# A change to a kernel

A Trainium2 kernel in raw Bass. Each change is traced through the code before it is run; then its result is given, and at the end why.

## The inputs

The reference program's inputs, by name, type and shape:

~~~text
x: float32 [4, 256, 256]
ctx_1024: float32 [4, 256, 128]
L0_attn_q_kernel: float32 [256, 2048]
L0_attn_k_kernel: float32 [256, 512]
L0_attn_v_kernel: float32 [256, 512]
L0_attn_out_kernel: float32 [2048, 256]
L0_xattn_Wq: float32 [128, 128]
L0_xattn_bq: float32 [128]
L0_xattn_Wk: float32 [128, 128]
L0_xattn_bk: float32 [128]
L0_ffn_shared_w1: float32 [2, 256, 176]
L0_ffn_shared_b1: float32 [2, 176]
L0_ffn_shared_w2: float32 [2, 176, 256]
L0_ffn_shared_b2: float32 [2, 256]
L0_ffn_routed_w1: float32 [16, 256, 176]
L0_ffn_routed_b1: float32 [16, 176]
L0_ffn_routed_w2: float32 [16, 176, 256]
L0_ffn_routed_b2: float32 [16, 256]
L0_ffn_centroids: float32 [16, 256]
L0_ffn_bias: float32 [16]
~~~

## The kernel

This version passes the check below. Parts that the changes do not touch are left out, as marked.

~~~python
from contextlib import ExitStack
import numpy as np
import concourse.bass as bass
from concourse import mybir
F32 = mybir.dt.float32
F32R = mybir.dt.float32r
ALU = mybir.AluOpType
ACT = mybir.ActivationFunctionType
AX = mybir.AxisListType
P = 128
B, T, C = 4, 256, 256
KC = C // P
TT = T // P
NT = B * TT
H, HK, D = 16, 4, 128
G = H // HK
W = 128
SCALE = float(1.0 / np.sqrt(D))
MASKED = -1e30
CX = 128
NS, NR, KR, FF = 2, 16, 4, 176
NE = NS + NR
F = NE * FF
NC = -(-F // P)
LAST = F - (NC - 1) * P
GB = 16
EPS = 1e-5
THETA = 10000.0
# ... lines 29 to 49 stand in the diff
    return NROPE * b + ROPES.index(s) + 1
def split_count(b, s):
    return NSPLIT * b + SPLITS.index(s) + 1
def head_count(b, h):
    return H * b + h + 1 + AHEAD
# ... lines 55 to 70 left out
def decoder_layer(nc, x, ctx_in, wq, wk, wv, wo, xwq, xbq, xwk, xbk, sw1, sb1, sw2, sb2,
                  rw1, rb1, rw2, rb2, cent, gbias, cos_c, sin_c, mask_c, ident_c, out, gates_d):
    es = ExitStack()
    with es:
        def sb(name, shape, dt=F32, where=es):
            return where.enter_context(nc.sbuf_tensor(name, shape, dt))
        def sem(name):
            return es.enter_context(nc.semaphore(name))
        bank = [es.enter_context(nc.psum_tensor(f"bank{i}", [P, HALF], F32)) for i in range(8)]
        proj_bank, score_bank, prob_bank = bank[0:2], bank[2:4], bank[4:6]
# ... lines 81 to 86 stand in the diff
        ln_std = sb("ln_std", [P, NT])
        ln_rstd = sb("ln_rstd", [P, NT])
        att = ExitStack()
        stage = sb("stage", [P, 4, 1024], F32, att)
        wq_hi = sb("wq_hi", [P, KC, H * D], F32R, att)
        wq_lo = sb("wq_lo", [P, KC, H * D], F32R, att)
        wk_hi = sb("wk_hi", [P, KC, HK * D], F32R, att)
        wk_lo = sb("wk_lo", [P, KC, HK * D], F32R, att)
        wv_hi = sb("wv_hi", [P, KC, HK * D], F32R, att)
        wv_lo = sb("wv_lo", [P, KC, HK * D], F32R, att)
        wo_hi = sb("wo_hi", [P, H, C], F32R, att)
        wo_lo = sb("wo_lo", [P, H, C], F32R, att)
# ... lines 99 to 112 left out
        top = sb("top", [P, 2, 2], F32, att)
        ntop = sb("ntop", [P, 2, 2], F32, att)
        probs = sb("probs", [P, RING, 3 * W], F32, att)
# ... lines 116 to 121 stand in the diff
        oT_lo = sb("oT_lo", [P, 2, HALF], F32R, att)
        att.close()
# ... lines 124 to 141 stand in the diff
        x2T = sb("x2T", [P, KC, N])
        x2T_hi = sb("x2T_hi", [P, KC, N], F32R)
        x2T_lo = sb("x2T_lo", [P, KC, N], F32R)
# ... lines 145 to 170 left out
        ld_ident, ld_tables, ld_res = sem("ld_ident"), sem("ld_tables"), sem("ld_res")
        ld_xb = sem("ld_xb")
        ld_stage = [sem(f"ld_stage{i}") for i in range(4)]
        w_hi, w_lo = sem("w_hi"), sem("w_lo")
        projected, emptied = sem("projected"), sem("emptied")
        swap_done, rope_mul, rope_add = sem("swap_done"), sem("rope_mul"), sem("rope_add")
        split_hi = sem("split_hi")
        scored, score_read, top_done = sem("scored"), sem("score_read"), sem("top_done")
        exp_done, rsum_done, norm_done = sem("exp_done"), sem("rsum_done"), sem("norm_done")
        turned, pT_hi_done, pT_done = sem("turned"), sem("pT_hi_done"), sem("pT_done")
        pv_done, oT_hi_done, oT_done = sem("pv_done"), sem("oT_hi_done"), sem("oT_done")
        attn_done, res_done = sem("attn_done"), sem("res_done")
        ld_ctx, ld_w1, ld_w2, ld_small = sem("ld_ctx"), sem("ld_w1"), sem("ld_w2"), sem("ld_small")
# ... lines 184 to 194 left out
        wq_v = wq.rearrange("(k p) n -> p k n", p=P)
        wk_v = wk.rearrange("(k p) n -> p k n", p=P)
        wv_v = wv.rearrange("(k p) n -> p k n", p=P)
        wo_v = wo.rearrange("(h p) n -> p h n", p=P)
        ctx_v = ctx_in.rearrange("b (t p) c -> p (b t) c", p=P)
# ... lines 200 to 210 stand in the diff
        @block.sync
        def _(sp):
            sp.dma_start(ident[:], ident_c).then_inc(ld_ident, 16)
            sp.dma_start(xb[:], x[0].rearrange("(t p) c -> p t c", p=P)).then_inc(ld_xb, 16)
            for n in range(4):
                sp.dma_start(stage_view(n), PIECES[n][0]).then_inc(ld_stage[n % 4], 16)
                if n == 0:
# ... lines 218 to 223 stand in the diff
            sp.dma_start(res[:], x_tiles).then_inc(ld_res, 16)
# ... lines 225 to 231 stand in the diff
            for k in range(KC):
                sp.dma_start(w1_v[:, k, 0:NS], s1[:, k]).then_inc(ld_w1, 16)
                sp.dma_start(w1_v[:, k, NS:NE], r1[:, k]).then_inc(ld_w1, 16)
# ... lines 235 to 241 left out
            sp.dma_start(w2_raw[0:part, full, :], s2[full * P:SF]).then_inc(ld_w2, 16)
            sp.dma_start(w2_raw[part:P, full, :], r2[0:first]).then_inc(ld_w2, 16)
            sp.dma_start(w2_raw[:, full + 1:NC - 1, :],
# ... lines 245 to 255 stand in the diff
            sp.dma_start(b2_rows[NR:NR + NS, :], sb2).then_inc(ld_small, 16)
            sp.wait_ge(dve, place("dve", "b1 cleared"))
            s_b, r_b = sb1.rearrange("e f -> (e f)"), rb1.rearrange("e f -> (e f)")
# ... lines 259 to 288 left out
            sp.wait_ge(stored, 16 * NT)
        @block.tensor
        def _(e):
# ... lines 292 to 295 left out
            def slot(b, s):
                n, kind, j = SLOTS.index(s), s[0], int(s[1])
                o = proj_bank[n % 2]
                if not (isinstance(b, int) and b == 0 and n < 2):
                    e.wait_ge(emptied, slot_count(b, s) - 2)
                if kind == "x":
                    e.wait_ge(ld_xb, 16 * (b + 1))
# ... lines 303 to 316 stand in the diff
                            f = slice((2 * j + a) * D, (2 * j + a + 1) * D)
                            mm = three(o[:, a * T:(a + 1) * T], wh[:, k, f], wl[:, k, f],
                                       xT_hi[:, k, :], xT_lo[:, k, :], k == 0, k == KC - 1)
                mm.then_inc(projected, 1)
            def score(b, h):
                s = h // 2
                e.wait_ge(rope_add, rope_count(b, f"q{s}"))
                e.wait_ge(score_read, head_count(b, h - 2))
                q = queryT[:, s % 4, h % 2, :]
                o = score_bank[h % 2]
                nc.tensor.matmul(o[:, 0:W], q[:, 0:W], keyT[:, h // G, 0:W], start=True, stop=True)
# ... lines 328 to 333 stand in the diff
                    mm = nc.tensor.transpose(prob_bank[h % 2][:, k * W:(k + 1) * W],
# ... lines 335 to 343 stand in the diff
                for kind in kinds:
                    t = 0 if kind < 2 else 1
                    mm = three(pv_bank[:], v_hi[:, t, f], v_lo[:, t, f],
                               pT_hi[:, g % 2, kind, :, :].rearrange("p a q -> p (a q)"),
                               pT_lo[:, g % 2, kind, :, :].rearrange("p a q -> p (a q)"),
                               kind == kinds[0], kind == kinds[-1])
                mm.then_inc(pv_done, 1)
# ... lines 351 to 357 stand in the diff
                    mm = three(attn_bank[:, blk * C:(blk + 1) * C], oT_hi[:, blk, q], oT_lo[:, blk, q],
                               wo_hi[:, G * g + a, :], wo_lo[:, G * g + a, :],
                               g == 0 and blk == 0 and a == 0, g == HK - 1 and a == G - 1,
# ... lines 361 to 389 stand in the diff
                n[0] += 1
# ... lines 391 to 427 stand in the diff
                    for t in range(TT):
                        mm = nc.tensor.transpose(bank[b][:, k * T + t * P:k * T + (t + 1) * P],
                                                 x1[:, TT * b + t, k * P:(k + 1) * P], ident[:])
                step(mm, f"x1T {b}")
            for b in range(B):
                after("act", f"x1T {b}"), after("act", f"attT {b}")
                for t in range(TT):
                    for k in range(KC):
                        mm = nc.tensor.matmul(bank[4 + b][:, t * T:(t + 1) * T], x1T[:, b, k, t * P:(t + 1) * P],
# ... lines 437 to 443 left out
            mm = nc.tensor.transpose(bank[0][:, 64:64 + NC], b1_rows[:], ident[0:NC, 0:NC])
# ... lines 445 to 515 left out
        def _(e):
            def piece(n):
                e.wait_ge(ld_stage[n % 4], 16 * (n // 4 + 1))
                nc.scalar.copy(PIECES[n][1], stage_view(n)).then_inc(w_hi, 1)
            def slot(b, s):
                n, kind, j = SLOTS.index(s), s[0], int(s[1])
                o = proj_bank[n % 2]
                e.wait_ge(projected, slot_count(b, s))
                if kind == "x":
                    nc.scalar.copy(xT_hi[:, j, :], o[:, 0:T]).then_inc(split_hi, 1)
                elif kind == "v":
                    nc.scalar.copy(v_hi[:, j, :], o[:]).then_inc(split_hi, 1)
                else:
                    r = ROPES.index(s)
                    if not (isinstance(b, int) and b == 0 and r < 2):
                        e.wait_ge(rope_mul, rope_count(b, s) - 2)
                    half = D // 2
                    nc.scalar.copy(swapped[0:half, r % 2, :], o[half:D, :])
                    nc.scalar.copy(swapped[half:D, r % 2, :], o[0:half, :]).then_inc(swap_done, 1)
            def softmax_exp(b, h):
                u, w = h % 2, h % RING
                e.wait_ge(top_done, head_count(b, h))
                e.wait_ge(norm_done, head_count(b, h - RING))
                nc.scalar.activation(probs[:, w, 0:W], scores[:, u, 0:W], ACT.Exp, bias=ntop[:, u, 0:1],
                                     scale=SCALE, accum_out=psums[:, w, 0:1])
                nc.scalar.activation(probs[:, w, W:3 * W], scores[:, u, W:3 * W], ACT.Exp, bias=ntop[:, u, 1:2],
                                     scale=SCALE, accum_out=psums[:, w, 1:2]).then_inc(exp_done, 1)
            def probs_hi(b, h):
                e.wait_ge(turned, head_count(b, h))
                nc.scalar.copy(pT_hi[:, (h // G) % 2, :, h % G, :],
                               prob_bank[h % 2][:, 0:3 * W].rearrange("p (k q) -> p k q", k=3)).then_inc(pT_hi_done, 1)
# ... lines 547 to 581 stand in the diff
                n[0] += 1
                ins.then_inc(act, 1)
            def after(name):
# ... lines 585 to 607 stand in the diff
                after(f"x1T {b}")
                step(nc.scalar.copy(x1T[:, b, :, :].rearrange("p k r -> p (k r)"), bank[b][:]), f"x1T {b}")
# ... lines 610 to 619 left out
            def split_w1(c, par, n=P):
                nc.scalar.copy(w1_hi[:, par, :, 0:n], w1_raw[:, :, bass.ds(c * P, n)]).then_inc(w1_hi_done, 1)
            def split_w2(c, par, n=P):
                nc.scalar.copy(w2_hi[0:n, par, :], w2_raw[0:n, bass.ds(c, 1), :].rearrange("p a c -> p (a c)")).then_inc(w2_hi_done, 1)
            def relu(c, par, h, n=P):
                e.wait_ge(z_done, 2 * c + h + 1)
                e.sem_inc(act_passed, 1)
                nc.scalar.activation(hid[0:n, par, h * HALF:(h + 1) * HALF], bank[2 * par + h][0:n, :], ACT.Relu,
                                     bias=b1_cols[0:n, bass.ds(c, 1)]).then_inc(relu_done, 1)
# ... lines 629 to 657 left out
        def _(e):
            low = lambda o, full, hi: nc.vector.tensor_tensor(o, full, hi.bitcast(F32), ALU.subtract)
            def piece(n):
                e.wait_ge(w_hi, n + 1)
                low(PIECES[n][2], stage_view(n), PIECES[n][1]).then_inc(w_lo, 1)
            def slot(b, s):
                n, kind, j = SLOTS.index(s), s[0], int(s[1])
                o = proj_bank[n % 2]
                if kind in "xv":
                    e.wait_ge(split_hi, split_count(b, s))
                    if kind == "x":
                        low(xT_lo[:, j, :], o[:, 0:T], xT_hi[:, j, :]).then_inc(emptied, 1)
                    else:
# ... lines 671 to 676 stand in the diff
                nc.vector.tensor_tensor(by_cos[:, r % 2, :], o[:], cos_t[:], ALU.mult).then_inc(emptied, 1)
                nc.vector.tensor_tensor(by_sin[:, r % 2, :], swapped[:, r % 2, :], sin_t[:], ALU.mult).then_inc(rope_mul, 1)
            def mask_and_top(b, h):
                u = h % 2
                e.wait_ge(scored, H * b + h + 1)
                e.wait_ge(exp_done, head_count(b, h - 2))
                e.sem_inc(dve_passed, 1)
                o = score_bank[u]
                nc.vector.tensor_tensor_reduce(scores[:, u, 0:W], o[:, 0:W], mask[:, W:2 * W], 1.0, NEVER,
                                               ALU.add, ALU.max, top[:, u, 0:1])
                nc.vector.tensor_tensor_reduce(scores[:, u, W:3 * W], o[:, W:3 * W], mask[:], 1.0, NEVER,
                                               ALU.add, ALU.max, top[:, u, 1:2]).then_inc(score_read, 1)
                e.wait_ge(score_read, head_count(b, h))
                nc.vector.tensor_scalar(ntop[:, u, :], top[:, u, :], -SCALE, None, ALU.mult).then_inc(top_done, 1)
            def recip(b, h):
                e.wait_ge(exp_done, head_count(b, h))
                nc.vector.reciprocal(rsums[:, h % RING, :], psums[:, h % RING, :]).then_inc(rsum_done, 1)
            def probs_lo(b, h):
                e.wait_ge(pT_hi_done, head_count(b, h))
                g = (h // G) % 2
                low(pT_lo[:, g, :, h % G, :], prob_bank[h % 2][:, 0:3 * W].rearrange("p (k q) -> p k q", k=3),
                    pT_hi[:, g, :, h % G, :]).then_inc(pT_done, 1)
# ... lines 699 to 742 stand in the diff
                n[0] += 1
                ins.then_inc(dve, 1)
            def after(name):
                e.wait_ge(pe, place("pe", name))
            def after_act(name):
# ... lines 748 to 753 stand in the diff
                settle()
                for t in tiles:
# ... lines 756 to 760 left out
            def ln_apply(dst, src, which, tiles, tag):
# ... lines 762 to 765 left out
                for t in tiles:
                    step(nc.vector.tensor_scalar(dst[:, t, :], src[:, t, :], ln_mv[:, t, 0:1], ln_rstd[:, t:t + 1],
                                                 ALU.subtract, ALU.mult), f"x{which} {t}")
# ... lines 769 to 791 stand in the diff
                tiles = slice(TT * b, TT * (b + 1))
                step(nc.vector.tensor_tensor(res[:, tiles, :], bank[4 + b][:].rearrange("p (t c) -> p t c", t=TT),
# ... lines 794 to 872 left out
        def _(e):
            def slot(b, s):
                if s[0] not in "kq":
                    return
                r, j = ROPES.index(s), int(s[1])
                o = keyT[:, 2 * j:2 * j + 2, :] if s[0] == "k" else queryT[:, j % 4, :, :]
                e.wait_ge(rope_mul, rope_count(b, s))
                nc.gpsimd.tensor_tensor(o.rearrange("p a t -> p (a t)"), by_cos[:, r % 2, :], by_sin[:, r % 2, :],
                                        ALU.add).then_inc(rope_add, 1)
            def normalise(b, h):
                u = h % RING
                e.wait_ge(rsum_done, head_count(b, h))
                e.wait_ge(turned, head_count(b, h - RING))
                e.sem_inc(pool_passed, 1)
# ... lines 887 to 908 stand in the diff
                                        w1_hi[:, par, :, 0:n].bitcast(F32), ALU.subtract).then_inc(w1_done, 1)
            def low_w2(c, par, n=P):
# ... lines 911 to 915 left out
            with e.Fori(0, (NC - 3) // 2) as cc:
                for par in range(2):
                    low_w1(2 * cc + par + 2, par)
# ... lines 919 to 933 stand in the diff
       "gates", "gatesT", "yT 0", "yT 1"]
    + [n for q in range(2) for n in [f"yres {u}" for u in range(2 * q, 2 * q + 2)] + [f"{w} 3 {t}" for w in ("stats", "aggr") for t in range(4 * q, 4 * q + 4)] + [f"var 3 {q}"]]
# ... lines 936 to 941 left out
def kernel(**inputs):
# ... lines 943 to 948 left out
    for name, a in [(n, inputs[n]) for n in _INS] + list(consts.items()):
        a = np.ascontiguousarray(a)
        arrays[f"in_{name}"] = a
        args.append(nc.dram_tensor(f"in_{name}", a.shape, mybir.dt.from_np(a.dtype), kind="ExternalInput").ap())
# ... lines 953 to 957 left out
~~~

## The check

Each version is built for the chip and then run in the instruction-level simulator with its race detector on. The run must end, and the outputs must be finite and agree with the reference within bounds. A version can fail by a data race, a semaphore race, a deadlock, NaN or inf, wrong values, a read of memory that it has not written, or a refusal by the build. The simulator fills memory that was never written with NaN and refuses most reads of bytes that still belong to an earlier tile. The race detector takes semaphore waits and drains, with what follows from them, as order. Queue order serves between TensorE's matmuls and transposes, except in the row-tile case below; on another engine it does not order a compute instruction's write after an earlier compute instruction's read, whatever the distance. It also counts as data races, when nothing orders them, two engines on one PSUM bank and 32-partition quadrant, reads included; two matmuls from different row tiles of one tiling mode into one bank and quadrant; and two Pool instructions in which different Q7 cores both read or both write the same 16 partitions, the cores being counted from each operand's start partition. A wait on an engine's compute instruction covers its earlier compute instructions. Most reads of SBUF or PSUM bytes last written under another tensor's name are refused, padding included.

## Change 1, to the kernel above

~~~diff
--- before.py
+++ after.py
@@ -29,21 +29,60 @@
 N = B * T
 HALF = 512
 NEVER = -3e38
-SLOTS = ["x0", "x1", "k0", "k1", "q0", "q1", "v0", "v1", "q2", "q3", "q4", "q5", "q6", "q7"]
+SLOT_AT = {"x0": -6, "x1": -6, "k0": -4, "q0": -3, "q1": -2.25, "q2": -1.5, "q3": 0.75, "q4": 2.25, "k1": 3.5,
+           "q5": 4.25, "v0": 6, "v1": 6.75, "q6": 7.75, "q7": 8.5}
+SLOTS = sorted(SLOT_AT, key=lambda s: SLOT_AT[s])
 NSLOT = len(SLOTS)
 ROPES = [s for s in SLOTS if s[0] in "kq"]
 NROPE = len(ROPES)
 SPLITS = [s for s in SLOTS if s[0] in "xv"]
 NSPLIT = len(SPLITS)
-STEP_SLOTS = {0: ["q2"], 2: ["q3"], 4: ["q4"], 6: ["q5"], 8: ["q6"], 10: ["q7"]}
-NEXT_SLOTS = {12: ["x0"], 13: ["x1"], 16: ["k0"], 17: ["k1"], 18: ["q0"], 19: ["q1"], 21: ["v0"], 22: ["v1"]}
-LAG = 3
-STEPS = H + LAG + 4
-RING = 4
+WINDOW = -6
+RING = 2
 AHEAD = RING
-def due(i, lag):
-    g, rest = divmod(i - lag, G)
-    return g if rest == 0 and 0 <= g < HK else None
+WORK_AT = {
+    "pe": {"slot": 0, "score": 0, "turn": 3.5, "values0": 8.25, "values1": 9.5, "out0": 10.5, "out1": 13},
+    "act": {"slot": 0, "exp": 1, "probs_hi": 3, "heads_hi0": 7.75, "heads_hi1": 9},
+    "dve": {"slot": 0, "top": -0.5, "recip": 1, "probs_lo": 3.25, "heads_lo0": 8, "heads_lo1": 9.25,
+            "residual": 24.5},
+    "pool": {"slot": 0, "normalise": 0.25},
+}
+PIECE_NAMES = ["k", "q0", "q1", "q2", "v", "q3", "o0", "o1", "o2", "o3"]
+PIECE_AT = dict(zip(PIECE_NAMES, (-5.9, -5.0, -3.1, 0.5, 2.5, 5.0, 6.0, 7.0, 8.0, 9.0)))
+ONCE_AT = {
+    "pe": {"ctx turned": -5.5, "ctx projected": -3.5, "energy 0": -1.2, "energy 1": -1.1, "energy 2": -0.4,
+           "energy 3": -0.3, "attT 0": 1.2, "attT 1": 1.4, "attT 2": 2.1, "attT 3": 2.3},
+    "act": {"ctx turned": -4.9, "ctx projected": -3, "e_exp 0": -0.2, "e_exp 1": -0.1, "e_exp 2": 0.6,
+            "e_exp 3": 0.7, "attT 0": 1.6, "attT 1": 1.8, "attT 2": 2.5, "attT 3": 2.8},
+    "dve": {"ctx turned": -4.9, "ctx projected": -3, "e_top 0": -0.8, "e_top 1": -0.7, "e_top 2": -0.1,
+            "e_top 3": 0.1, "e_norm 0": 0.8, "e_norm 1": 0.9, "e_norm 2": 1.5, "e_norm 3": 1.6},
+    "pool": {},
+}
+def window_order(engine):
+    events = []
+    for work, lag in WORK_AT[engine].items():
+        if work == "slot":
+            events += [(SLOT_AT[s] + lag, work, s) for s in SLOTS if engine != "pool" or s in ROPES]
+        elif work == "residual":
+            events.append((lag, work, 0))
+        elif work[-1] in "01":
+            events += [(G * g + lag, work, g) for g in range(HK)]
+        else:
+            events += [(h + lag, work, h) for h in range(H)]
+    turns = [(WINDOW + (at - WINDOW) % H, int((at - WINDOW) // H), work, of) for at, work, of in events]
+    assert all(window in (0, 1) for _, window, _, _ in turns), engine
+    turns += [(at, "once", name, 0) for name, at in ONCE_AT[engine].items()]
+    if engine in ("act", "dve"):
+        turns += [(at, "once", "piece", PIECE_NAMES.index(name)) for name, at in PIECE_AT.items()]
+    return [(window, work, of) for _, window, work, of in sorted(turns, key=lambda e: e[0])]
+def take_turn(engine, b, windows, doers):
+    for window, work, of in window_order(engine):
+        if window not in windows:
+            continue
+        if window == "once":
+            doers["once"](work, of)
+        else:
+            doers[work](b - window, of)
 def slot_count(b, s):
     return NSLOT * b + SLOTS.index(s) + 1
 def rope_count(b, s):
@@ -81,6 +120,7 @@
         pv_bank, attn_bank = bank[6], bank[7]
         ident = sb("ident", [P, P])
         res = sb("res", [P, NT, C])
+        attT = sb("attT", [P, B, KC, T])
         ln_stats = sb("ln_stats", [P, NT, 6])
         ln_mv = sb("ln_mv", [P, NT, 2])
         ln_var = sb("ln_var", [P, NT])
@@ -116,6 +156,19 @@
         psums = sb("psums", [P, RING, 2], F32, att)
         rsums = sb("rsums", [P, RING, 2], F32, att)
         nprobs = sb("nprobs", [P, RING, 3 * W], F32, att)
+        cross = ExitStack()
+        ctx_sb = sb("ctx_sb", [P, NT, CX], F32, cross)
+        xw = sb("xw", [P, 2, CX], F32, cross)
+        xb_cols = sb("xb_cols", [P, 2], F32, cross)
+        ctxT = sb("ctxT", [P, N], F32, cross)
+        xwT = sb("xwT", [P, 2, D], F32, cross)
+        xqT = sb("xqT", [P, N], F32, cross)
+        xkT = sb("xkT", [P, N], F32, cross)
+        e_ntop = sb("e_ntop", [P, B, 2], F32, cross)
+        e_exp = sb("e_exp", [P, B, 2, T], F32, cross)
+        e_sum = sb("e_sum", [P, B, 2], F32, cross)
+        e_rsum = sb("e_rsum", [P, B, 2], F32, cross)
+        cross.close()
         pT_hi = sb("pT_hi", [P, 2, 3, G, W], F32R, att)
         pT_lo = sb("pT_lo", [P, 2, 3, G, W], F32R, att)
         oT_hi = sb("oT_hi", [P, 2, HALF], F32R, att)
@@ -124,18 +177,6 @@
         w1_raw = sb("w1_raw", [P, KC, F])
         w2_raw = sb("w2_raw", [P, NC, C])
         assert KC * F + NC * C <= 4096 + 2 * KC * (H + 2 * HK) * D
-        ctx_sb = sb("ctx_sb", [P, NT, CX])
-        xw = sb("xw", [P, 2, CX])
-        xb_cols = sb("xb_cols", [P, 2])
-        ctxT = sb("ctxT", [P, N])
-        xwT = sb("xwT", [P, 2, D])
-        xqT = sb("xqT", [P, N])
-        xkT = sb("xkT", [P, N])
-        e_ntop = sb("e_ntop", [P, B, 2])
-        e_exp = sb("e_exp", [P, B, 2, T])
-        e_sum = sb("e_sum", [P, B, 2])
-        e_rsum = sb("e_rsum", [P, B, 2])
-        attT = sb("attT", [P, B, KC, T])
         x1 = sb("x1", [P, NT, C])
         x1T = sb("x1T", [P, B, KC, T])
         x2 = sb("x2", [P, NT, C])
@@ -200,11 +241,14 @@
         out_v = out.rearrange("b (t p) c -> p (b t) c", p=P)
         def heads4(t, j):
             return t[:, :, j * HALF:(j + 1) * HALF]
-        PIECES = [(wk_v, wk_hi[:], wk_lo[:], KC), (wv_v, wv_hi[:], wv_lo[:], KC)]
-        PIECES += [(heads4(wq_v, j), heads4(wq_hi, j), heads4(wq_lo, j), KC) for j in range(4)]
-        PIECES += [(wo_v[:, 4 * j:4 * j + 4, :], wo_hi[:, 4 * j:4 * j + 4, :],
-                    wo_lo[:, 4 * j:4 * j + 4, :], 4) for j in range(4)]
-        K_PIECE, V_PIECE, Q_PIECE, O_PIECE = 0, 1, 2, 6
+        by_name = {"k": (wk_v, wk_hi[:], wk_lo[:], KC), "v": (wv_v, wv_hi[:], wv_lo[:], KC)}
+        for j in range(4):
+            by_name[f"q{j}"] = (heads4(wq_v, j), heads4(wq_hi, j), heads4(wq_lo, j), KC)
+            by_name[f"o{j}"] = (wo_v[:, 4 * j:4 * j + 4, :], wo_hi[:, 4 * j:4 * j + 4, :],
+                                wo_lo[:, 4 * j:4 * j + 4, :], 4)
+        PIECES = [by_name[name] for name in PIECE_NAMES]
+        def piece_count(name):
+            return PIECE_NAMES.index(name) + 1
         def stage_view(n):
             return stage[:, n % 4, :].rearrange("p (k n) -> p k n", k=PIECES[n][3])
         block = es.enter_context(nc.Block())
@@ -218,6 +262,12 @@
                     sp.dma_start(cos_t[:], cos_c).then_inc(ld_tables, 16)
                     sp.dma_start(sin_t[:], sin_c).then_inc(ld_tables, 16)
                     sp.dma_start(mask[:], mask_c).then_inc(ld_tables, 16)
+                    sp.dma_start(xw[:, 0, :], xwq).then_inc(ld_ctx, 16)
+                    sp.dma_start(xw[:, 1, :], xwk).then_inc(ld_ctx, 16)
+                    sp.dma_start(xb_cols[:, 0:1], xbq.rearrange("(d a) -> d a", a=1)).then_inc(ld_ctx, 16)
+                    sp.dma_start(xb_cols[:, 1:2], xbk.rearrange("(d a) -> d a", a=1)).then_inc(ld_ctx, 16)
+                if n == 1:
+                    sp.dma_start(ctx_sb[:], ctx_v).then_inc(ld_ctx, 16)
             for n in range(4, len(PIECES)):
                 sp.wait_ge(w_lo, n - 3)
                 sp.dma_start(stage_view(n), PIECES[n][0]).then_inc(ld_stage[n % 4], 16)
@@ -225,7 +275,7 @@
             with sp.Fori(0, B - 1) as b:
                 sp.wait_ge(projected, slot_count(b, "x1"))
                 sp.dma_start(xb[:], x[bass.ds(b + 1, 1)].rearrange("a (t p) c -> p (a t) c", p=P)).then_inc(ld_xb, 16)
-            sp.wait_ge(projected, slot_count(B - 1, "q7"))
+            sp.wait_ge(projected, slot_count(B - 1, SLOTS[-1]))
             s1 = sw1.rearrange("e (k p) f -> p k e f", p=P)
             r1 = rw1.rearrange("e (k p) f -> p k e f", p=P)
             w1_v = w1_raw[:].rearrange("p k (e f) -> p k e f", f=FF)
@@ -245,11 +295,6 @@
                          r2[first:first + mid * P].rearrange("(n p) c -> p n c", p=P)).then_inc(ld_w2, 16)
             sp.dma_start(w2_raw[0:LAST, NC - 1, :], r2[first + mid * P:NR * FF]).then_inc(ld_w2, 16)
             sp.wait_ge(res_done, B + 1)
-            sp.dma_start(ctx_sb[:], ctx_v).then_inc(ld_ctx, 16)
-            sp.dma_start(xw[:, 0, :], xwq).then_inc(ld_ctx, 16)
-            sp.dma_start(xw[:, 1, :], xwk).then_inc(ld_ctx, 16)
-            sp.dma_start(xb_cols[:, 0:1], xbq.rearrange("(d a) -> d a", a=1)).then_inc(ld_ctx, 16)
-            sp.dma_start(xb_cols[:, 1:2], xbk.rearrange("(d a) -> d a", a=1)).then_inc(ld_ctx, 16)
             sp.dma_start(cent_sb[:], cent).then_inc(ld_small, 16)
             sp.dma_start(gbias_sb[:], gbias.rearrange("(a n) -> a n", a=1).broadcast_to((P, NR))).then_inc(ld_small, 16)
             sp.dma_start(b2_rows[0:NR, :], rb2).then_inc(ld_small, 16)
@@ -303,14 +348,14 @@
                     for t in range(TT):
                         mm = nc.tensor.transpose(o[:, t * P:(t + 1) * P], xb[:, t, j * P:(j + 1) * P], ident[:])
                 elif kind == "v":
-                    e.wait_ge(w_lo, V_PIECE + 1)
+                    e.wait_ge(w_lo, piece_count("v"))
                     for k in range(KC):
                         tok = slice(j * P, (j + 1) * P)
                         mm = three(o[:], xT_hi[:, k, tok], xT_lo[:, k, tok], wv_hi[:, k, :], wv_lo[:, k, :],
                                    k == 0, k == KC - 1)
                 else:
                     wh, wl = (wk_hi, wk_lo) if kind == "k" else (wq_hi, wq_lo)
-                    e.wait_ge(w_lo, K_PIECE + 1 if kind == "k" else Q_PIECE + j // 2 + 1)
+                    e.wait_ge(w_lo, piece_count("k" if kind == "k" else f"q{j // 2}"))
                     e.wait_ge(emptied, slot_count(b, "x1"))
                     for a in range(2):
                         for k in range(KC):
@@ -328,6 +373,8 @@
                 nc.tensor.matmul(o[:, W:3 * W], q[:, W:2 * W], keyT[:, h // G, :],
                                  start=True, stop=True).then_inc(scored, 1)
             def turn(b, h):
+                if isinstance(b, int) and b == 0 and h == 0:
+                    after("act", "attT 3")
                 e.wait_ge(norm_done, head_count(b, h))
                 e.wait_ge(pT_done, head_count(b, h - 2))
                 for k in range(3):
@@ -335,9 +382,8 @@
                                              nprobs[:, h % RING, k * W:(k + 1) * W], ident[:])
                 mm.then_inc(turned, 1)
             def values(b, g, blk):
-                if blk == 0:
-                    e.wait_ge(pT_done, head_count(b, G * g + G - 1))
-                    e.wait_ge(emptied, slot_count(b, "v1"))
+                e.wait_ge(pT_done, head_count(b, G * g + G - 1))
+                e.wait_ge(emptied, slot_count(b, "v1"))
                 e.wait_ge(oT_done, pv_count(b, g, blk) - 1)
                 f = slice(g * D, (g + 1) * D)
                 kinds = [0] if blk == 0 else [1, 2]
@@ -351,7 +397,7 @@
             def project_out(b, g, blk):
                 if g == 0 and blk == 0:
                     e.wait_ge(res_done, b + 1)
-                e.wait_ge(w_lo, O_PIECE + g + 1)
+                e.wait_ge(w_lo, piece_count(f"o{g}"))
                 e.wait_ge(oT_done, pv_count(b, g, blk))
                 for a in range(G):
                     q = slice(a * W, (a + 1) * W)
@@ -361,29 +407,6 @@
                                skip_group_check=True)
                 if g == HK - 1 and blk == 1:
                     mm.then_inc(attn_done, 1)
-            def batch(b, more):
-                for i in range(STEPS):
-                    if i < H:
-                        score(b, i)
-                    for s in STEP_SLOTS.get(i, []):
-                        slot(b, s)
-                    if more:
-                        for s in NEXT_SLOTS.get(i, []):
-                            slot(b + 1, s)
-                    if LAG <= i < H + LAG:
-                        turn(b, i - LAG)
-                    for blk in range(2):
-                        if (g := due(i, LAG + 4 + blk)) is not None:
-                            values(b, g, blk)
-                    for blk in range(2):
-                        if (g := due(i, LAG + 6 + blk)) is not None:
-                            project_out(b, g, blk)
-            e.wait_ge(ld_ident, 16)
-            for s in SLOTS[:8]:
-                slot(0, s)
-            with e.Fori(0, B - 1) as b:
-                batch(b, True)
-            batch(B - 1, False)
             n = [0]
             def step(mm, name):
                 assert ORDER["pe"][n[0]] == name, (ORDER["pe"][n[0]], name)
@@ -391,37 +414,48 @@
                 mm.then_inc(pe, 1)
             def after(engine, name):
                 e.wait_ge({'act': act, 'dve': dve}[engine], place(engine, name))
-            e.wait_ge(ld_ctx, 16 * 5)
+            def once(work, of):
+                if work == "ctx turned":
+                    e.wait_ge(ld_ctx, 16 * 5)
+                    for a in range(2):
+                        mm = nc.tensor.transpose(bank[3][:, a * D:(a + 1) * D], xw[:, a, :], ident[:])
+                    step(mm, "xwT")
+                    for h in range(2):
+                        for t in range(4):
+                            mm = nc.tensor.transpose(bank[6 + h][:, t * P:(t + 1) * P], ctx_sb[:, 4 * h + t, :], ident[:])
+                        step(mm, f"ctxT {h}")
+                elif work == "ctx projected":
+                    after("act", "ctxT 0"), after("dve", "ctxT 1")
+                    for a in range(2):
+                        for h in range(2):
+                            mm = nc.tensor.matmul(bank[4 + 2 * a + h][:], xwT[:, a, :], ctxT[:, h * HALF:(h + 1) * HALF],
+                                                  start=True, stop=True)
+                            step(mm, f"xp {a} {h}")
+                elif work[:-2] == "energy":
+                    c = int(work[-1])
+                    after("act", "xqT 1"), after("dve", "xkT 1")
+                    for t in range(TT):
+                        r = slice(c * T + t * P, c * T + (t + 1) * P)
+                        mm = nc.tensor.matmul(bank[4 + c][:, t * T:(t + 1) * T], xqT[:, r],
+                                              xkT[:, c * T:(c + 1) * T], start=True, stop=True)
+                    step(mm, work)
+                else:
+                    c = int(work[-1])
+                    after("dve", f"e_norm {c}")
+                    for k in range(KC):
+                        for t in range(TT):
+                            mm = nc.tensor.transpose(bank[4 + c][:, k * T + t * P:k * T + (t + 1) * P],
+                                                     e_exp[:, c, t, k * P:(k + 1) * P], ident[:])
+                    step(mm, work)
+            doers = {"slot": slot, "score": score, "turn": turn, "once": once,
+                     "values0": lambda b, g: values(b, g, 0), "values1": lambda b, g: values(b, g, 1),
+                     "out0": lambda b, g: project_out(b, g, 0), "out1": lambda b, g: project_out(b, g, 1)}
+            e.wait_ge(ld_ident, 16)
+            take_turn("pe", 0, (0, "once"), doers)
+            with e.Fori(1, B) as b:
+                take_turn("pe", b, (0, 1), doers)
+            take_turn("pe", B, (1,), doers)
             e.wait_ge(res_done, B + 1)
-            for h in range(2):
-                for t in range(4):
-                    mm = nc.tensor.transpose(bank[2 + h][:, t * P:(t + 1) * P], ctx_sb[:, 4 * h + t, :], ident[:])
-                step(mm, f"ctxT {h}")
-            for a in range(2):
-                mm = nc.tensor.transpose(bank[0][:, a * D:(a + 1) * D], xw[:, a, :], ident[:])
-            step(mm, "xwT")
-            after("act", "ctxT 0"), after("act", "xwT"), after("dve", "ctxT 1")
-            for a in range(2):
-                for h in range(2):
-                    o = bank[[0, 1, 4, 5][2 * a + h]]
-                    mm = nc.tensor.matmul(o[:], xwT[:, a, :], ctxT[:, h * HALF:(h + 1) * HALF], start=True, stop=True)
-                    step(mm, f"xp {a} {h}")
-            after("act", "xqT 1"), after("dve", "xkT 1")
-            E_BANK = [2, 3, 0, 1]
-            for b in range(B):
-                for t in range(TT):
-                    r = slice(b * T + t * P, b * T + (t + 1) * P)
-                    mm = nc.tensor.matmul(bank[E_BANK[b]][:, t * T:(t + 1) * T], xqT[:, r],
-                                          xkT[:, b * T:(b + 1) * T], start=True, stop=True)
-                step(mm, f"energy {b}")
-            for b in range(B):
-                after("dve", f"e_norm {b}")
-                o = bank[[4, 5, 6, 7][b]]
-                for k in range(KC):
-                    for t in range(TT):
-                        mm = nc.tensor.transpose(o[:, k * T + t * P:k * T + (t + 1) * P],
-                                                 e_exp[:, b, t, k * P:(k + 1) * P], ident[:])
-                step(mm, f"attT {b}")
             for b in range(B):
                 after("dve", f"x1 {2 * b + 1}")
                 for k in range(KC):
@@ -547,35 +581,6 @@
             def heads_hi(b, g, blk):
                 e.wait_ge(pv_done, pv_count(b, g, blk))
                 nc.scalar.copy(oT_hi[:, blk, :], pv_bank[:]).then_inc(oT_hi_done, 1)
-            def batch(b, more):
-                for i in range(STEPS):
-                    if i < H:
-                        softmax_exp(b, i)
-                    for s in STEP_SLOTS.get(i, []):
-                        slot(b, s)
-                    if more:
-                        for s in NEXT_SLOTS.get(i, []):
-                            slot(b + 1, s)
-                    if LAG <= i < H + LAG:
-                        probs_hi(b, i - LAG)
-                    for blk in range(2):
-                        if (g := due(i, LAG + 4 + blk)) is not None:
-                            heads_hi(b, g, blk)
-            e.sem_inc(exp_done, AHEAD)
-            e.sem_inc(pT_hi_done, AHEAD)
-            e.sem_inc(oT_hi_done, 1)
-            e.sem_inc(pv_done, 1)
-            slot(0, "x0"), slot(0, "x1")
-            piece(0)
-            piece(1)
-            piece(2)
-            for s in SLOTS[2:8]:
-                slot(0, s)
-            for m in range(3, len(PIECES)):
-                piece(m)
-            with e.Fori(0, B - 1) as b:
-                batch(b, True)
-            batch(B - 1, False)
             n = [0]
             def step(ins, name):
                 assert ORDER["act"][n[0]] == name, (ORDER["act"][n[0]], name)
@@ -585,23 +590,40 @@
                 e.wait_ge(pe, place("pe", name))
             def after_dve(name):
                 e.wait_ge(dve, place("dve", name))
-            after("ctxT 0")
-            step(nc.scalar.copy(ctxT[:, 0:HALF], bank[2][:]), "ctxT 0")
-            after("xwT")
-            step(nc.scalar.copy(xwT[:].rearrange("p a d -> p (a d)"), bank[0][:, 0:2 * D]), "xwT")
-            for h in range(2):
-                after(f"xp 0 {h}")
-                step(nc.scalar.activation(xqT[:, h * HALF:(h + 1) * HALF], bank[h][:], ACT.Identity,
-                                          bias=xb_cols[:, 0:1]), f"xqT {h}")
-            for b in range(B):
-                after_dve(f"e_top {b}")
-                for t in range(TT):
-                    ins = nc.scalar.activation(e_exp[:, b, t, :], bank[[2, 3, 0, 1][b]][:, t * T:(t + 1) * T], ACT.Exp,
-                                               bias=e_ntop[:, b, t:t + 1], accum_out=e_sum[:, b, t:t + 1])
-                step(ins, f"e_exp {b}")
-            for b in range(B):
-                after(f"attT {b}")
-                step(nc.scalar.copy(attT[:, b, :, :].rearrange("p k r -> p (k r)"), bank[4 + b][:]), f"attT {b}")
+            def once(work, of):
+                if work == "piece":
+                    piece(of)
+                elif work == "ctx turned":
+                    after("xwT")
+                    step(nc.scalar.copy(xwT[:].rearrange("p a d -> p (a d)"), bank[3][:, 0:2 * D]), "xwT")
+                    after("ctxT 0")
+                    step(nc.scalar.copy(ctxT[:, 0:HALF], bank[6][:]), "ctxT 0")
+                elif work == "ctx projected":
+                    for h in range(2):
+                        after(f"xp 0 {h}")
+                        step(nc.scalar.activation(xqT[:, h * HALF:(h + 1) * HALF], bank[4 + h][:], ACT.Identity,
+                                                  bias=xb_cols[:, 0:1]), f"xqT {h}")
+                elif work[:-2] == "e_exp":
+                    c = int(work[-1])
+                    after_dve(f"e_top {c}")
+                    for t in range(TT):
+                        ins = nc.scalar.activation(e_exp[:, c, t, :], bank[4 + c][:, t * T:(t + 1) * T], ACT.Exp,
+                                                   bias=e_ntop[:, c, t:t + 1], accum_out=e_sum[:, c, t:t + 1])
+                    step(ins, work)
+                else:
+                    c = int(work[-1])
+                    after(work)
+                    step(nc.scalar.copy(attT[:, c, :, :].rearrange("p k r -> p (k r)"), bank[4 + c][:]), work)
+            for s in (exp_done, pT_hi_done):
+                e.sem_inc(s, AHEAD)
+            for s in (oT_hi_done, pv_done):
+                e.sem_inc(s, 1)
+            doers = {"slot": slot, "exp": softmax_exp, "probs_hi": probs_hi, "once": once,
+                     "heads_hi0": lambda b, g: heads_hi(b, g, 0), "heads_hi1": lambda b, g: heads_hi(b, g, 1)}
+            take_turn("act", 0, (0, "once"), doers)
+            with e.Fori(1, B) as b:
+                take_turn("act", b, (0, 1), doers)
+            take_turn("act", B, (1,), doers)
             after_dve("var 1")
             step(nc.scalar.activation(ln_std[:], ln_var[:], ACT.Sqrt), "std 1")
             for b in range(B):
@@ -671,6 +693,8 @@
                         low(v_lo[:, j, :], o[:], v_hi[:, j, :]).then_inc(emptied, 1)
                     return
                 r = ROPES.index(s)
+                if isinstance(b, int) and b == 0 and r == 0:
+                    e.wait_ge(ld_tables, 48)
                 e.wait_ge(swap_done, rope_count(b, s))
                 if not (isinstance(b, int) and b == 0 and r < 2):
                     e.wait_ge(rope_add, rope_count(b, s) - 2)
@@ -699,44 +723,10 @@
             def heads_lo(b, g, blk):
                 e.wait_ge(oT_hi_done, pv_count(b, g, blk))
                 low(oT_lo[:, blk, :], pv_bank[:], oT_hi[:, blk, :]).then_inc(oT_done, 1)
-            def residual(b):
+            def residual(b, _):
                 e.wait_ge(attn_done, b + 1)
                 r = res[:, bass.ds(b * TT, TT), :]
                 nc.vector.tensor_tensor(r, attn_bank[:].rearrange("p (t c) -> p t c", t=TT), r, ALU.add).then_inc(res_done, 1)
-            def batch(b, more):
-                for i in range(STEPS):
-                    if i < H:
-                        mask_and_top(b, i)
-                    if 1 <= i < H + 1:
-                        recip(b, i - 1)
-                    for s in STEP_SLOTS.get(i, []):
-                        slot(b, s)
-                    if more:
-                        for s in NEXT_SLOTS.get(i, []):
-                            slot(b + 1, s)
-                    if LAG <= i < H + LAG:
-                        probs_lo(b, i - LAG)
-                    for blk in range(2):
-                        if (g := due(i, LAG + 4 + blk)) is not None:
-                            heads_lo(b, g, blk)
-                residual(b)
-            for s in (score_read, top_done, rsum_done, pT_done):
-                e.sem_inc(s, AHEAD)
-            for s in (oT_done, res_done):
-                e.sem_inc(s, 1)
-            slot(0, "x0"), slot(0, "x1")
-            piece(0)
-            piece(1)
-            piece(2)
-            e.wait_ge(ld_tables, 48)
-            for s in SLOTS[2:8]:
-                slot(0, s)
-            for m in range(3, len(PIECES)):
-                piece(m)
-            e.wait_ge(ld_res, 16)
-            with e.Fori(0, B - 1) as b:
-                batch(b, True)
-            batch(B - 1, False)
             n = [0]
             def step(ins, name):
                 assert ORDER["dve"][n[0]] == name, (ORDER["dve"][n[0]], name)
@@ -748,6 +738,43 @@
                 e.wait_ge(act, place("act", name))
             def settle():
                 e.wait_ge(dve, n[0])
+            def once(work, of):
+                if work == "piece":
+                    piece(of)
+                elif work == "ctx turned":
+                    after("ctxT 1")
+                    step(nc.vector.tensor_copy(ctxT[:, HALF:N], bank[7][:]), "ctxT 1")
+                elif work == "ctx projected":
+                    for h in range(2):
+                        after(f"xp 1 {h}")
+                        step(nc.vector.tensor_scalar(xkT[:, h * HALF:(h + 1) * HALF], bank[6 + h][:], xb_cols[:, 1:2], None,
+                                                     ALU.add), f"xkT {h}")
+                elif work[:-2] == "e_top":
+                    c = int(work[-1])
+                    after(f"energy {c}")
+                    step(nc.vector.tensor_reduce(e_ntop[:, c, :], bank[4 + c][:].rearrange("p (t s) -> p t s", t=TT),
+                                                 AX.X, ALU.max, negate=True), work)
+                else:
+                    c = int(work[-1])
+                    after_act(f"e_exp {c}")
+                    step(nc.vector.reciprocal(e_rsum[:, c, :], e_sum[:, c, :]), f"e_rsum {c}")
+                    settle()
+                    for t in range(TT):
+                        ins = nc.vector.tensor_scalar(e_exp[:, c, t, :], e_exp[:, c, t, :], e_rsum[:, c, t:t + 1], None,
+                                                      ALU.mult)
+                    step(ins, work)
+            for s in (score_read, top_done, rsum_done, pT_done):
+                e.sem_inc(s, AHEAD)
+            for s in (oT_done, res_done):
+                e.sem_inc(s, 1)
+            doers = {"slot": slot, "top": mask_and_top, "recip": recip, "probs_lo": probs_lo, "once": once,
+                     "heads_lo0": lambda b, g: heads_lo(b, g, 0), "heads_lo1": lambda b, g: heads_lo(b, g, 1),
+                     "residual": residual}
+            take_turn("dve", 0, (0, "once"), doers)
+            e.wait_ge(ld_res, 16)
+            with e.Fori(1, B) as b:
+                take_turn("dve", b, (0, 1), doers)
+            take_turn("dve", B, (1,), doers)
             def ln_sums(src, which, tiles, tag):
                 for t in tiles:
                     step(nc.vector.bn_stats(ln_stats[:, t, :], src[:, t, :]), f"stats {which} {t}")
@@ -769,23 +796,6 @@
             e.wait_ge(res_done, B + 1)
             step(nc.vector.memset(b1_rows[:], 0.0), "b1 cleared")
             ln_sums(res, 1, range(NT), "1")
-            after("ctxT 1")
-            step(nc.vector.tensor_copy(ctxT[:, HALF:N], bank[3][:]), "ctxT 1")
-            for h in range(2):
-                after(f"xp 1 {h}")
-                step(nc.vector.tensor_scalar(xkT[:, h * HALF:(h + 1) * HALF], bank[4 + h][:], xb_cols[:, 1:2], None,
-                                             ALU.add), f"xkT {h}")
-            for b in range(B):
-                after(f"energy {b}")
-                step(nc.vector.tensor_reduce(e_ntop[:, b, :], bank[[2, 3, 0, 1][b]][:].rearrange("p (t s) -> p t s", t=TT),
-                                             AX.X, ALU.max, negate=True), f"e_top {b}")
-            for b in range(B):
-                after_act(f"e_exp {b}")
-                step(nc.vector.reciprocal(e_rsum[:, b, :], e_sum[:, b, :]), f"e_rsum {b}")
-                settle()
-                for t in range(TT):
-                    ins = nc.vector.tensor_scalar(e_exp[:, b, t, :], e_exp[:, b, t, :], e_rsum[:, b, t:t + 1], None, ALU.mult)
-                step(ins, f"e_norm {b}")
             ln_apply(x1, res, 1, range(NT), "1")
             for b in range(B):
                 after(f"xm {b}")
@@ -887,22 +897,13 @@
                 nc.gpsimd.tensor_scalar(nprobs[:, u, 0:W], probs[:, u, 0:W], rsums[:, u, 0:1], 1.0, ALU.mult, ALU.mult)
                 nc.gpsimd.tensor_scalar(nprobs[:, u, W:3 * W], probs[:, u, W:3 * W], rsums[:, u, 1:2], 1.0,
                                         ALU.mult, ALU.mult).then_inc(norm_done, 1)
-            def batch(b, more):
-                for i in range(STEPS):
-                    if 1 <= i < H + 1:
-                        normalise(b, i - 1)
-                    for s in STEP_SLOTS.get(i, []):
-                        slot(b, s)
-                    if more:
-                        for s in NEXT_SLOTS.get(i, []):
-                            slot(b + 1, s)
-            e.sem_inc(norm_done, AHEAD)
-            e.sem_inc(turned, AHEAD)
-            for s in SLOTS[2:8]:
-                slot(0, s)
-            with e.Fori(0, B - 1) as b:
-                batch(b, True)
-            batch(B - 1, False)
+            for s in (norm_done, turned):
+                e.sem_inc(s, AHEAD)
+            doers = {"slot": slot, "normalise": normalise, "once": None}
+            take_turn("pool", 0, (0,), doers)
+            with e.Fori(1, B) as b:
+                take_turn("pool", b, (0, 1), doers)
+            take_turn("pool", B, (1,), doers)
             def low_w1(c, par, n=P):
                 e.wait_ge(w1_hi_done, c + 1)
                 nc.gpsimd.tensor_tensor(w1_lo[:, par, :, 0:n], w1_raw[:, :, bass.ds(c * P, n)],
@@ -919,15 +920,19 @@
                     low_w2(2 * cc + par + 2, par)
             low_w1(NC - 1, 0, LAST)
             low_w2(NC - 1, 0, LAST)
+def once_order(engine, steps):
+    return [n for w in sorted(ONCE_AT[engine], key=ONCE_AT[engine].get) for n in steps.get(w, [w])]
 ORDER = {
-    "pe": ["ctxT 0", "ctxT 1", "xwT"] + [f"xp {a} {h}" for a in range(2) for h in range(2)]
-    + [f"{w} {b}" for w in ("energy", "attT", "x1T", "xm") for b in range(B)] + ["smallT"]
+    "pe": once_order("pe", {"ctx turned": ["xwT", "ctxT 0", "ctxT 1"],
+                            "ctx projected": [f"xp {a} {h}" for a in range(2) for h in range(2)]})
+    + [f"{w} {b}" for w in ("x1T", "xm") for b in range(B)] + ["smallT"]
     + [f"x2T {b}" for b in range(B)] + ["router", "gatesT"] + [f"y {u}" for u in range(NT // 2)],
-    "act": ["ctxT 0", "xwT", "xqT 0", "xqT 1"] + [f"e_exp {b}" for b in range(B)] + [f"attT {b}" for b in range(B)]
+    "act": once_order("act", {"ctx turned": ["xwT", "ctxT 0"], "ctx projected": ["xqT 0", "xqT 1"]})
     + ["std 1"] + [f"x1T {b}" for b in range(B)] + ["smallT", "std 2"] + [f"x2T {b}" for b in range(B)]
     + ["sig", "yT 0", "yT 1", "std 3 0", "std 3 1"],
-    "dve": ["b1 cleared"] + [f"{w} 1 {t}" for w in ("stats", "aggr") for t in range(NT)] + ["var 1", "ctxT 1", "xkT 0", "xkT 1"]
-    + [f"e_top {b}" for b in range(B)] + [f"{w} {b}" for b in range(B) for w in ("e_rsum", "e_norm")]
+    "dve": once_order("dve", {"ctx turned": ["ctxT 1"], "ctx projected": ["xkT 0", "xkT 1"],
+                              **{f"e_norm {b}": [f"e_rsum {b}", f"e_norm {b}"] for b in range(B)}})
+    + ["b1 cleared"] + [f"{w} 1 {t}" for w in ("stats", "aggr") for t in range(NT)] + ["var 1"]
     + ["rstd 1"] + [f"x1 {t}" for t in range(NT)] + [f"xres {b}" for b in range(B)] + ["gates ready"]
     + [f"{w} 2 {t}" for w in ("stats", "aggr") for t in range(NT)] + ["var 2", "rstd 2"] + [f"x2 {t}" for t in range(NT)]
     + ["x2T_hi 0", "x2T_hi 1", "x2T_lo", "choice", "best", "best four", "taken", "chosen", "open", "gate sum", "gate clip", "gate rsum",
~~~

### Trace

1. The hunks in order.
   - Constants: SLOT_AT, WINDOW=-6, RING 4→2, AHEAD=RING, the WORK_AT, PIECE_AT and ONCE_AT tables, `window_order`, `take_turn`.
   - SBUF: attT's allocation moves ahead of the `att` stack. The ctx tensors move into a `cross` stack, closed before pT_hi, pT_lo and oT are allocated, so those share its bytes.
   - PIECES are reordered and `piece_count` is added.
   - SP: ctx loads go early, and the last-slot wait becomes `SLOTS[-1]`.
   - PE: `turn` waits for attT 3 once; `values` waits in both blocks; cross attention runs in banks 3 to 7 inside the window.
   - ACT, DVE and Pool: the same reordering. The ORDER lists are rebuilt.

2. Slot order. Sorted by SLOT_AT: x0, x1, k0, q0, q1, q2, q3, q4, k1, q5, v0, v1, q6, q7. ROPES is k0, q0, q1, q2, q3, q4, k1, q5, q6, q7. Every engine adds lag 0 for slots, so all four see one order. Window wrap: at=-6 to 8.5 gives window 0 for slots below 10. `score` h=10..15 wraps to window 1 at -6..-1. `out1` g=3 is at 25, so (25+6)%16=15, position 9, window 1. `residual` at 24.5 lands at 8.5, window 1; DVE `residual` waits for attn_done from PE's position 9, which is legal if nothing PE needs before 9 sits behind it on DVE.

3. Does head work precede its keys? `score(b,h)` waits only for q{h//2}, while it reads keyT[h//G]. k0 writes keyT 0:2 and precedes q0. k1 writes keyT 2:4 at 3.5, but q4 at 2.25 precedes k1. Score 8 (group 2) is at position 8, after q5 (4.25), and waits for rope_add of q4 only, count 6 in the batch, whereas k1 is count 7. So does anything order k1's add before score 8? Pool performs the add; PE's `score(b,8)` waits `score_read >= head_count(b,6)`. Top 6 on DVE is at position 5.5, after slot k1 (3.5) and q5 (4.25). DVE slot q5 (r=7) waits `rope_add >= rope_count(b,"q5")-2`, which is 6, not 7. k1's own DVE wait is for count 5.

4. Other chains from the Pool k1 add to score 8. score_read for head 6 also follows `exp_done >= head_count(b,4)` in top 6. exp 4 needs norm_done of head 2 (RING=2), and Pool normalise 2 is at 2.25, before k1's 3.5. Pool's order: normalise h at h+0.25, so normalise 3 is 3.25, k1 3.5, normalise 4 4.25, q5 4.25. norm_done of head 4 comes after k1's add; a wait on an engine's compute instruction covers its earlier compute instructions.
   - Exp 6 waits for norm 4, and top 8 waits for exp 6, but score 8 waits only for top 6.
   - PE `turn` h sits at h+3.5: turn 4 is at 7.5, before score 8 at 8. It waits `norm_done >= head_count(b,4)`, so PE has waited for normalise 4, which follows k1's add on Pool.
   
   That closes the read of keyT[2].

5. Is queryT or keyT overwritten too early? queryT has 4 buffers; q4 reuses q0's. Pool's q4 add waits for rope_mul only, at 2.25, and the readers are scores 0 and 1. Pool before q4: normalise 2 sits at 2.25. Both are 2.25; the sort is stable and slot comes first in WORK_AT, so q4 precedes normalise 2, but normalise 1 at 1.25 waits rsum_done 1, which follows exp 1, top 1 and score 1. Closed.
   - q5 at 4.25 overwrites q1 (heads 2, 3); normalise 3 at 3.25 covers score 3. q6 at 7.75 against heads 4, 5: normalise 5 at 5.25. q7 at 8.5 against heads 6, 7: normalise 7 at 7.25.
   - Next batch: q0 at -3 (13 of the previous) overwrites q4 (heads 8, 9): normalise 9 at 9.25 wraps to -5.75. q1 at -2.25 (13.75) against heads 10, 11: normalise 11 at 11.25. q2 at 14.5 against heads 12, 13: normalise 13 at 13.25. q3 at 16.75 against 14, 15: normalise 15 at 15.25.
   - k0 at 12 overwrites groups 0, 1 (heads to 7), closed by normalise 7; k1 at 19.5 against head 15, closed by 15.25.

6. RING=2 slots for probs and nprobs. Exp h waits norm h-2; normalise waits `turned` h-2. psums slot h%2 is rewritten by exp h, and recip h-2 read it before normalise h-2. rsums slot rewritten by recip h at h+1: readers are normalise h-2, and exp h waited norm_done h-2. Initial increments of AHEAD=2 suit head_count(0,-2)=1 or (0,-1)=2, at most 2. PE needs `score_read` h-2 and `pT_done` h-2, also covered. `top` waits exp h-2: ntop's reader is finished.

   Deadlock test on the tight ring: exp 2 (ACT position 3) precedes probs_hi 0 (3)? `exp` comes earlier in the table. Exp 2 needs norm 0 (Pool 0.25, needs recip 0, DVE 1, after exp 0). Fine. Normalise 2 (2.25) waits turned 0, PE 3.5. PE before 3.5: score 3 (3) needs score_read 1; k1 and q3, q4 slots. Pool q3 (0.75) and q4 precede. k1 slot at 3.5 on PE ties with turn 0; slot first. PE k1 slot waits emptied of the slot two before, q3, whose DVE work is at 0.75. ACT slot k1 at 3.5 waits rope_mul of q3. DVE k1 slot waits rope_add of q3. None needs turn 0. Exp 3 (ACT 4) waits norm 1, Pool 1.25, whose `turned` -1 is initial. Top 4 (DVE 3.5) waits exp 2. Top 5 (4.5) waits exp 3. DVE k1's add on Pool follows normalise 3 (3.25), which needs turned 1, PE 4.5; before that PE has q5 (4.25), needing emptied of q4, by DVE at 2.25; q4's rope_mul needs rope_add of q2. DVE q5 (4.25) waits rope_add 6 (q4), ahead of normalise 2. Score 4 (4) needs rope_add of q2. Fine.

7. A middle trip with the wrapped tail. v0 at 6 overwrites v_hi[:,0], read by values of the previous batch; values1 g=3 at 21.5 is position 5.5. ACT v0's copy waits `projected` of v0, which PE issues after values1 3, and in-order matmul completion covers it. v1 (6.75) likewise. Does values g=0 (8.25) need v1 at 6.75? `emptied` v1 is waited for. x0 next batch at 10 overwrites xT_hi, last read by q7 (8.5): ACT waits projected x0. xT_lo follows.

8. pT_hi rewrite: g%2 buffer, probs_hi for head 8 (ACT 11) against values1 of g=0 (PE 9.5). ACT waits `turned` 8, PE 11.5, after values1. Closed. oT_hi[blk] rewritten at values of g+1: PE's out1 of g (4g+13) comes after values1 of g+1 (4g+13.5)? No: 13 < 13.5, and out0 at 10.5 < 12.25. heads_hi waits pv_done of the later values. Closed. pv_bank: values1 waits oT_done pv_count-1, DVE heads_lo0 at 8, fine; values0 of g+1 needs heads_lo1 of g.

   attn_bank: out0 g=0 at 10.5 is position -5.5 of window 1; wait, in correction, (10.5+6)%16=0.5, so position -5.5, before out1 3 of the same batch at position 9. The previous batch's out1 3 ends at 9, then out0 0 waits `res_done >= b+1`, which residual b-1 at DVE 8.5 supplies. Tie at DVE 8.5? Residual only waits attn_done.

   DVE after position 8.5 in that cycle: top 9 at 8.5 sits ahead of residual in the table; q7 at 8.5 too. PE items before position 9 needed by residual: values1 3, out0 3 at 22.5 (6.5), turns. PE score 9 at 9 ties ahead of out1, needing score_read 7. heads_lo0 0 (DVE 8) waits values0 0 (8.25). DVE probs_lo, recip 8 at 9 stay behind. No cycle is seen.

9. The first trip with cross attention. Banks: xwT in bank 3, ctxT in 6 and 7, xp in 4 to 7, energy and attT in 4+c. Score head 1 uses bank 3 at position 1; xwT's read by ACT was waited for through ctxT 0 (ACT order xwT, ctxT 0). xp 1 0 in bank 6 follows ctxT 0; bank 7 follows ctxT 1. Energy waits xqT 1 and xkT 1, which cover all four banks. attT c waits e_norm c, after e_exp and e_top. Turn 0 (banks 4, 5) waits attT 3.

   values0 g=0 needs bank 6 free and out0 g=0 bank 7: after turn 0. out0 g=0 is later.

10. Bytes shared with pT and oT. First write of pT_hi is probs_hi 0, after turn 0, which waited for attT 3 on ACT, after every cross reader on PE (attT transposes, in order before ACT's copies), DVE e_norm and ACT. oT lies later still. Name reuse is written before read: pT_hi is written for all four heads of a group and three kinds before `values`. The cross sizes in floats per partition are 1024+256+2+1024+256+1024+1024+8+2048+8+8=6682 against pT's 2×3072 plus oT's 2×1024=8192, so cross fits inside.

   The later tensors x1, x2 and the rest follow `att.close()`. The unseen part of the build places them.

11. Cross deadlock and counters. ACT "ctx turned" at -4.9 precedes x slots? Slots x0, x1 at -6, pieces k (-5.9), q0 (-5.0), then ctx. PE: x, ctx turned (-5.5), k0 (-4). PIECES wait: SP `n-3` frees staging; q2 loaded n=3 without wait. PE slot v at 6 needs piece v, DVE 2.5; q6 at 7.75 needs q3 at 5.0. o0 at 6.0 precedes out0. DVE e_top 0 (-0.8) after energy 0 (PE -1.2), e_exp 0 (ACT -0.2), e_norm 0 (DVE 0.8), attT 0 (PE 1.2), ACT 1.6. DVE "e_top 3" 0.1 after energy 3 (-0.3). e_norm 3 (1.6) after e_exp 3 (0.7). PE attT 3 at 2.3, ACT 2.8. ld_ctx total is 5 loads, 80. ACT and DVE read xb_cols behind it through PE.

   DVE's e_norm rescales e_exp after ACT, with `settle` for e_rsum. ORDER by sorted ONCE_AT: PE xwT, ctxT 0, ctxT 1, xp, energies, attT; matches. DVE's top 0 at -0.5 lies between; not a step.

12. Removed waits. `ld_res` still precedes residual, since window 0 of b=0 holds none. `ld_tables` moves to r==0 and covers mask_and_top after it. Fori(1,B) gives b-window of 0..B-1; symbolic b=1 window 1 means batch 0, waits computed arithmetically. `slot` with symbolic b-0 is fine. xb: SP waits x1 projected. SP's w1_raw and w2_raw loads overlay stage and weights, and wait `projected` of q7 of the last batch; the wo pieces' overlay is asserted only to reach 4096+2·KC·(H+2HK)·D, so wo is excluded. v1 precedes q6 and q7. Staging was read before.

13. Forecast. The riskiest new accesses are score 8's read of k1's keys, closed by `turn` 4's norm_done wait, and pT_hi over the cross bytes, closed by `after("act", "attT 3")`. ACT's probs_hi 0 and DVE e_norm ordering follow the same wait. No fault is found in the printed lines; a pass is the forecast.

Verdict before the run: it passes the check (chance of passing: 70 in 100).

### Result

The version passed the check.

## Why change 1 passed

A near version deadlocked:

~~~text
DeadlockException: Deadlock detected!
simulate(): machine quiescent with 8 timeline(s) still parked — deadlock:
  Core 0: ACT waits for PE, PE waits for ACT.
  The program has branches, so an instruction said to be still to come may never run.
  Core 0: ACT is stuck at I-1732 (TensorCopy, kernel.py:579): turned (Sem122) is 2 and must be >= 3. PE I-367 (Matmult, kernel.py:381) would add 1, but comes 3 instructions after I-364, where PE is stuck; 31 more instructions would add to it.
[cut]
~~~

From that version to this one:

~~~diff
--- before.py
+++ after.py
@@ -54,5 +54,5 @@
            "energy 3": -0.3, "attT 0": 1.2, "attT 1": 1.4, "attT 2": 2.1, "attT 3": 2.3},
     "act": {"ctx turned": -4.9, "ctx projected": -3, "e_exp 0": -0.2, "e_exp 1": -0.1, "e_exp 2": 0.6,
-            "e_exp 3": 0.7, "attT 0": 2.0, "attT 1": 2.2, "attT 2": 2.9, "attT 3": 3.1},
+            "e_exp 3": 0.7, "attT 0": 1.6, "attT 1": 1.8, "attT 2": 2.5, "attT 3": 2.8},
     "dve": {"ctx turned": -4.9, "ctx projected": -3, "e_top 0": -0.8, "e_top 1": -0.7, "e_top 2": -0.1,
             "e_top 3": 0.1, "e_norm 0": 0.8, "e_norm 1": 0.9, "e_norm 2": 1.5, "e_norm 3": 1.6},
~~~

The weak spot is the new first-trip wait in `turn`: `after("act", "attT 3")`. It keeps `turn` 0 off banks 4 and 5 until the attT copies have emptied the banks. PE then depends on ACT's copy, so ACT must issue that copy before any ACT work that needs `turn` 0.

That ACT work is `probs_hi` 0 at 3. It waits for `turned >= head_count(0, 0)`, which is 0 + 0 + 1 + 2 = 3; the two initial increments supply only 2. In `ONCE_AT["act"]` the passing version puts `"attT 3": 2.8`, ahead of 3. The sort therefore issues the copy first, PE's wait can be met and `turn` 0 makes `turned` 3.

The near version had `"attT 3": 3.1`. ACT then sat at `probs_hi` 0 with attT 3 behind it, while PE sat before `turn` 0. The message shows this: `turned` is 2 and must be at least 3, PE would add 1 three instructions after I-364, and ACT and PE wait for each other. The message does not name what I-364 waits for, but it has PE waiting for ACT, and of the three waits in `turn` only the attT 3 one is on a semaphore that ACT raises (`norm_done` comes from Pool, `pT_done` from DVE). The deciding rule comes from the code and the message: each engine runs its own in-order list, so a wait must not stand ahead of work that its own release needs.

On a chip. No chip run of this version is shown, and a pass in the simulator leaves that open.

The trace in hindsight. The forecast was right. The nearest steps are 9 and 11: step 9 places banks 4 and 5 behind attT 3, and step 11 lists "ACT 2.8". Neither compares 2.8 with `probs_hi` 0 at 3, and step 6's deadlock walk around `turn` 0 leaves the attT 3 wait out, so the margin of 0.2 that decides the case went unstated.

Step 5 is false in "normalise 9 at 9.25 wraps to -5.75": (9.25 + 6) % 16 is 15.25, so it stays at 9.25 in window 0. It still precedes q0 at 13, so the conclusion holds. Step 4 lists normalise 4 ahead of q5 on Pool; both are at 4.25 and `slot` comes first in the table, so q5 goes first, which changes nothing there because k1 at 3.5 still precedes normalise 4.

Step 10 leaves the placement of later tensors to unseen lines. The simulator pass settles that doubt, and the ring of two, for the simulator only.

To carry over. When work is merged into per-engine position tables, compare each new cross-engine wait with the releasing engine's list: the releasing item (here attT 3 on ACT) must come before any item there that needs the waiter's own result (here `probs_hi` 0).
